# A change to a kernel

A Trainium2 kernel in Tile for eight cores. Each change is traced through the code before it is run; then its result is given, and at the end why.

## The inputs

From the reference program:

~~~python
kernel_name = 'mk_adj_preln_d1_adj_256_ff77d3'
def setup_float32(seed: int = 0):
    np.random.seed(seed)
    _w = jnp.asarray
    def _rec_inputs():
        import jax
        import jax.numpy as jnp
        _gk = jax.random.key(0)
        x = 7.22e-05 + 1 * jax.random.normal(jax.random.fold_in(_gk, 1), (64, 256, 256), jnp.float32)
        _a = jax.random.bernoulli(jax.random.fold_in(_gk, 2), 0.0625, (64, 256, 256))
        _a = jnp.logical_or(_a, jnp.swapaxes(_a, -1, -2))
        _a = jnp.logical_or(_a, jnp.eye(256, dtype=bool))
        _af = _a.astype(jnp.float32)
        adj = _af
        return x, adj
    x, adj = _rec_inputs()
    def _L0_gnn_setup():
        import jax, jax.numpy as jnp
        import numpy as np
        from jax import lax
        DIM = 256
        EPS = 1e-05
        def _bn(h, g, b, m, v):
            scale = g / jnp.sqrt(v + EPS)
            return h * scale[None, :, None] + (b - m * scale)[None, :, None]
        def _conv1d(h, w, pad):
            return lax.conv_general_dilated(h, w, window_strides=(1,), padding=[(pad, pad)], dimension_numbers=('NCH', 'OIH', 'NCH'))
        key = jax.random.key(0)
        ks = jax.random.split(key, 16)
        bs, n, d = (16, 2048, DIM)
        s = 0.05
        return {'x': jax.random.normal(ks[0], (bs, n, d), jnp.float32), 'mask': jnp.ones((bs, n, n), jnp.float32), 'w_se': jax.random.normal(ks[1], (3, d), jnp.float32) * s, 'b_se': jnp.zeros((3,), jnp.float32), 'conv1_w': jax.random.normal(ks[2], (d, d, 1), jnp.float32) * s, 'bn1_g': jnp.ones((d,), jnp.float32), 'bn1_b': jnp.zeros((d,), jnp.float32), 'bn1_m': jnp.zeros((d,), jnp.float32), 'bn1_v': jnp.ones((d,), jnp.float32), 'conv2_w': jax.random.normal(ks[3], (d, d, 17), jnp.float32) * s, 'bn2_g': jnp.ones((d,), jnp.float32), 'bn2_b': jnp.zeros((d,), jnp.float32), 'bn2_m': jnp.zeros((d,), jnp.float32), 'bn2_v': jnp.ones((d,), jnp.float32), 'w_msg': jax.random.normal(ks[4], (d, d), jnp.float32) * s, 'b_msg': jnp.zeros((d,), jnp.float32), 'w_ih': jax.random.normal(ks[5], (3 * d, 2 * d), jnp.float32) * s, 'b_ih': jnp.zeros((3 * d,), jnp.float32), 'w_hh': jax.random.normal(ks[6], (3 * d, d), jnp.float32) * s, 'b_hh': jnp.zeros((3 * d,), jnp.float32)}
    _L0_gnn_all = _L0_gnn_setup()
    _L0_gnn_in = {k: v for k, v in _L0_gnn_all.items() if k in ('w_se', 'b_se', 'conv1_w', 'bn1_g', 'bn1_b', 'bn1_m', 'bn1_v', 'conv2_w', 'bn2_g', 'bn2_b', 'bn2_m', 'bn2_v', 'w_msg', 'b_msg', 'w_ih', 'b_ih', 'w_hh', 'b_hh', )}
    del _L0_gnn_all
    return {
        "x": x,
        "adj": adj,
        "L0_gnn_w_se": _L0_gnn_in["w_se"],
        "L0_gnn_b_se": _L0_gnn_in["b_se"],
        "L0_gnn_conv1_w": _L0_gnn_in["conv1_w"],
        "L0_gnn_bn1_g": _L0_gnn_in["bn1_g"],
        "L0_gnn_bn1_b": _L0_gnn_in["bn1_b"],
        "L0_gnn_bn1_m": _L0_gnn_in["bn1_m"],
        "L0_gnn_bn1_v": _L0_gnn_in["bn1_v"],
        "L0_gnn_conv2_w": _L0_gnn_in["conv2_w"],
        "L0_gnn_bn2_g": _L0_gnn_in["bn2_g"],
        "L0_gnn_bn2_b": _L0_gnn_in["bn2_b"],
        "L0_gnn_bn2_m": _L0_gnn_in["bn2_m"],
        "L0_gnn_bn2_v": _L0_gnn_in["bn2_v"],
        "L0_gnn_w_msg": _L0_gnn_in["w_msg"],
        "L0_gnn_b_msg": _L0_gnn_in["b_msg"],
        "L0_gnn_w_ih": _L0_gnn_in["w_ih"],
        "L0_gnn_b_ih": _L0_gnn_in["b_ih"],
        "L0_gnn_w_hh": _L0_gnn_in["w_hh"],
        "L0_gnn_b_hh": _L0_gnn_in["b_hh"],
    }
def setup_inputs():
    return {k: jnp.asarray(v).astype(jnp.bfloat16) for k, v in setup_float32(0).items()}
~~~

## The kernel

This version passes the check below.

~~~python
import concourse.bass as bass
import concourse.tile as tile
from concourse import mybir
from concourse.masks import make_identity
from concourse.replica_groups import get_cc_xor_peer_info
BF = mybir.dt.bfloat16
F32 = mybir.dt.float32
ALU = mybir.AluOpType
ACTF = mybir.ActivationFunctionType
ALL = ("core_a", "core_b", "hbm")
EPS = 1e-5
def input_shard_spec():
    return {
        "x": (ALL, None, None),
        "adj": (ALL, None, None),
        "L0_gnn_conv2_w": (ALL, None, None),
    }
def kernel(tc, ins, outs):
    nc = tc.nc
    x, adj = ins["x"], ins["adj"]
    g = {k[len("L0_gnn_"):]: v for k, v in ins.items() if k.startswith("L0_gnn_")}
    out = outs[0]
    NP = 4
    from contextlib import ExitStack
    st = ExitStack()
    const = st.enter_context(tc.sbuf_pool(name="const", bufs=1))
    work = st.enter_context(tc.sbuf_pool(name="work", bufs=2))
    cst = ExitStack()
    psp = st.enter_context(tc.psum_pool(name="psp", bufs=8))
    conv = cst.enter_context(tc.sbuf_pool(name="conv", bufs=1))
    def ps(shape, dt=F32, name="ps"):
        return psp.tile(shape, dt, name=name, tag="ps")
    ev1 = const.tile([128, 256, 18], BF, name="ev1")
    ev2 = [conv.tile([128, 256, 24], BF, name="ev2%d" % i) for i in range(3)]
    pid = nc.sync.partition_id()
    ident = const.tile([128, 128], BF, name="ident")
    make_identity(nc, ident[:])
    xs = [const.tile([128, 4, 256], BF, name="xs%d" % j) for j in range(NP)]
    mk = [const.tile([128, 4, 256], BF, name="mk%d" % j) for j in range(NP)]
    def load_pair(eng, dst, src, j):
        eng.dma_start(out=dst[:].rearrange("k (b a) d -> k b (a d)", b=2), in_=src[2 * j:2 * j + 2].rearrange("b (k a) d -> k b (a d)", a=2))
    c2n = const.tile([96, 258, 17], BF, name="c2n", tag="c2n_xc")
    vb = const.tile([128, 2, 14], BF, name="vb")
    wse = const.tile([128, 2, 4], BF, name="wse")
    epsb = const.tile([128, 1], F32, name="epsb")
    junk = const.tile([128, 1], F32, name="junk")
    signs = const.tile([128, 2, 4], F32, name="signs")
    warm = const.tile([128, 512], BF, name="warm")
    wn1 = const.tile([128, 2, 256], BF, name="wn1")
    wnm = const.tile([128, 2, 256], BF, name="wnm")
    gn = const.tile([32, 3, 768], BF, name="gn")
    one0 = const.tile([128, 128], BF, name="one0")
    bmsg = const.tile([128, 256], BF, name="bmsg")
    bse = const.tile([128, 3], BF, name="bse")
    half = const.tile([128, 4], F32, name="half")
    c1 = conv.tile([128, 2, 2, 3, 8, 70], BF, name="c1")
    dT = conv.tile([128, 2, 2, 3, 8, 70], BF, name="dT")
    dS = conv.tile([128, 2, 2, 3, 8, 70], BF, name="dS")
    dD = conv.tile([128, 2, 2, 3, 8, 70], BF, name="dD")
    FG = const.tile([128, 8, 128], BF, name="FG")
    GT = const.tile([128, 8, 128], BF, name="GT")
    FT = const.tile([128, 8, 128], BF, name="FT")
    v = nc.vector
    v.memset(warm[:], 0.0)
    v.memset(one0[:], 0.0)
    v.memset(epsb[:], EPS)
    for i, c in enumerate((1.0, -1.0, 0.5, -0.5)):
        v.memset(signs[:, :, i:i + 1], c)
    v.memset(half[:], -0.5)
    def load_vec(eng, c, n):
        w = g[n][:].shape[0] // 256
        if w == 1:
            eng.dma_start(out=vb[:, :, c], in_=g[n][:].rearrange("(k p) -> p k", p=128))
        else:
            for q in range(w):
                eng.dma_start(out=vb[:, :, c + q], in_=g[n][256 * q:256 * q + 256].rearrange("(k p) -> p k", p=128))
    def load_filters(eng, j):
        to = c2n[32 * j:32 * j + 32].rearrange("p i t -> p (i t)")[:, 17 - 2 * j:17 - 2 * j + 256 * 17]
        eng.dma_start(out=to, in_=g["conv2_w"][:, :, :].rearrange("o i t -> o (i t)"))
    load_pair(nc.sync, xs[0], x, 0)
    load_filters(nc.scalar, 0)
    load_pair(nc.sync, xs[1], x, 1)
    nc.sync.dma_start(out=wn1[:], in_=g["conv1_w"][:, :, 0].rearrange("(t p) i -> p t i", p=128))
    nc.sync.dma_start(out=wnm[:], in_=g["w_msg"][:, :].rearrange("(t p) i -> p t i", p=128))
    nc.sync.dma_start(out=bmsg[:], in_=g["b_msg"][:].partition_broadcast(128))
    load_vec(nc.sync, 7, "bn2_v")
    nc.sync.dma_start(out=bse[:], in_=g["b_se"][:].partition_broadcast(128))
    load_filters(nc.sync, 1)
    load_filters(nc.sync, 2)
    for i, n in enumerate(["bn2_g", "bn2_b", "bn2_m"]):
        load_vec(nc.sync, 4 + i, n)
    load_pair(nc.sync, xs[2], x, 2)
    for lo, hi, n in ((0, 512, "w_ih"), (512, 768, "w_hh")):
        nc.sync.dma_start(out=gn[:, :, lo:hi], in_=g[n][:, :].rearrange("(g o) k -> o g k", g=3)[bass.ds(pid * 32, 32), :, :])
    load_pair(nc.sync, xs[3], x, 3)
    load_vec(nc.sync, 8, "b_ih")
    load_vec(nc.sync, 11, "b_hh")
    load_pair(nc.sync, mk[0], adj, 0)
    load_pair(nc.sync, mk[1], adj, 1)
    load_pair(nc.sync, mk[2], adj, 2)
    load_pair(nc.sync, mk[3], adj, 3)
    cc = cst.enter_context(tc.collective(
        replica_groups=[list(range(8))],
        shared_outs=[ev1[:]] + [e[:] for e in ev2], sems=4))
    ET = mybir.EngineType
    order = ExitStack()
    order.enter_context(tc.manual_schedule(engines={ET.PE, ET.Activation, ET.DVE, ET.Pool}))
    for i, n in enumerate(["bn1_v", "bn1_g", "bn1_m", "bn1_b"]):
        load_vec(nc.gpsimd, (3, 0, 2, 1)[i], n)
    for c in range(3):
        nc.gpsimd.dma_start(out=wse[:, :, c], in_=g["w_se"][c, :].rearrange("(k p) -> p k", p=128))
    def keep_warm(n):
        pwarm = ps([128, 512], F32, "pwarm")
        for _ in range(n):
            nc.tensor.matmul(pwarm[:], lhsT=one0[:], rhs=warm[:], start=True, stop=True)
    for k in range(2):
        cm = c1[:, k].rearrange("p e x b q -> p (e x b) q")
        v.memset(cm[:, :, 0:2], 0.0)
        v.memset(cm[:, :, 66:70], 0.0)
    v.memset(one0[0:1, :], 1.0)
    v.memset(FG[:], 0.0)
    v.memset(FG[:, :, 12:14], 1.0)
    v.memset(FG[:, :, 46:48], 1.0)
    v.memset(GT[:], 0.0)
    pick = const.tile([96, 2, 4, 32], BF, name="pick")
    pk = nc.gpsimd
    pk.memset(pick[:], 0.0)
    for j in range(3):
        one = ident[32 * j:32 * j + 32, 32 * j:32 * j + 32].unsqueeze(1)
        to = pick[32 * j:32 * j + 32]
        lo, hi = ((0, 3), (1, 2), (1, 4))[j]
        pk.tensor_copy(to[:, 0, lo:hi, :], one.to_broadcast([32, hi - lo, 32]))
        if j == 1:
            pk.tensor_scalar(to[:, 0, 2:3, :], one, -1.0, None, ALU.mult)
    pk.tensor_scalar(pick[:, 1], pick[:, 0], -1.0, None, ALU.mult)
    pm1 = const.tile([32, 4, 32], BF, name="pm1")
    idb = ident[:32, :32].unsqueeze(1)
    v.tensor_copy(pm1[:, 0:3, :], idb.to_broadcast([32, 3, 32]))
    v.tensor_scalar(pm1[:, 3:4, :], idb, -1.0, None, ALU.mult)
    def run(fs):
        for f in fs:
            f()
    LN = {}
    def ln_tiles(j):
        LN[j] = [work.tile(sh, F32, name=n) for sh, n in (([128, 4, 6], "stt"), ([128, 4, 2], "mv"), ([128, 4], "rs"), ([128, 4], "nb"))]
        LN[j].append(work.tile([128, 4, 256], BF, name="hp"))
    def ln_sums(j, ts=range(4)):
        for t in ts:
            v.bn_stats(LN[j][0][:, t, :], xs[j][:, t, :])
    def ln_moments(j):
        stt, mv, rs, nb, hp = LN[j]
        for t in range(4):
            v.bn_aggr(mv[:, t, :], stt[:, t, :])
    def ln_scale(j, act):
        stt, mv, rs, nb, hp = LN[j]
        if act:
            nc.scalar.activation(rs[:], mv[:, :, 1], ACTF.Sqrt, bias=epsb[:])
        else:
            v.tensor_scalar(rs[:], mv[:, :, 1], EPS, None, ALU.add)
            nc.gpsimd.tensor_tensor(rs[:], rs[:], half[:, 0:4], ALU.pow)
    def ln_shift(j):
        stt, mv, rs, nb, hp = LN[j]
        v.reciprocal(rs[:], rs[:])
        v.scalar_tensor_tensor(nb[:], mv[:, :, 0], -1.0, rs[:], ALU.mult, ALU.mult)
    def ln_rows(j, on):
        stt, mv, rs, nb, hp = LN[j]
        for t, e in on:
            if e is nc.scalar:
                e.activation(hp[:, t, :], xs[j][:, t, :], ACTF.Identity, scale=rs[:, t:t + 1], bias=nb[:, t:t + 1])
            else:
                e.tensor_scalar(hp[:, t, :], xs[j][:, t, :], mv[:, t, 0:1], rs[:, t:t + 1], ALU.subtract, ALU.mult)
    def ln_stats(j):
        ln_tiles(j)
        ln_sums(j)
        ln_moments(j)
        ln_scale(j, False)
    def ln_apply(j):
        ln_rows(j, [(t, v) for t in range(4)])
    hT = const.tile([128, 2, 2048], BF, name="hT")
    xn = const.tile([128, 2, 2048], BF, name="xn")
    xc = const.tile([128, 2, 8, 2, 128], BF, name="xc", tag="c2n_xc")
    def h_transpose(j, on=(0, 0)):
        evac = []
        for k in range(2):
            ph = ps([128, 4, 128], BF, "ph")
            for t in range(4):
                nc.tensor.transpose(ph[:, t, :], LN[j][4][:, t, k * 128:(k + 1) * 128], ident[:])
            dst, src = hT[:, k, 512 * j:512 * j + 512], ph[:].rearrange("p t q -> p (t q)")
            if on[k] == 0:
                evac.append(lambda dst=dst, src=src: nc.scalar.activation(dst, src, ACTF.Relu))
            else:
                evac.append(lambda dst=dst, src=src: v.tensor_scalar(dst, src, 0.0, None, ALU.max))
        return evac
    m2 = [conv.tile([128, 32, 2, 4, 3], BF, name="m2%d" % i) for i in range(3)]
    inc2 = []
    pcs = {}
    PLACE = ((slice(0, 3), slice(0, 3)), (slice(1, 3), slice(2, 4)), (slice(1, 4), slice(0, 3)))
    def conv_weights(X, ks=(0, 1)):
        for k in ks:
            pc = ps([128, 4, 3, 32], F32, "pc")
            terms = []
            for b in range(3):
                if X:
                    terms.append((b, slice(0, 4), 96, 6 * b, pick[:, 1]))
                t = 6 * b + (0, 1, -1)[X]
                if X and t >= 0:
                    rows = 64 if t + 4 > 16 else 96
                    terms.append((b, slice(0, 4), rows, t, pick[0:rows, 0]))
                else:
                    terms += [(b, to, 32, t + 2 * i, pm1[:, c, :]) for i, (to, c) in enumerate(PLACE) if t + 2 * i >= 0]
            for n, (b, to, rows, t, rhs) in enumerate(terms):
                nc.tensor.matmul(pc[:, to, b, :], lhsT=c2n[0:rows, 128 * k + 1:128 * k + 129, t], rhs=rhs,
                                 start=n == 0, stop=n == len(terms) - 1, skip_group_check=True)
            pcs[X, k] = pc
    def conv_weights_copy(X, ks=(0, 1), copy=nc.scalar.copy):
        for k in ks:
            copy(m2[X][:, :, k].rearrange("p o i b -> p (i b) o"), pcs[X, k][:].rearrange("p i b o -> p (i b) o"))
    def conv_weights_send(X):
        inc2.append(cc.remote_dma_broadcast_einops(ev2[X][:].rearrange("p (r o) f -> p r (o f)", r=8), m2[X][:].rearrange("p o k i b -> p (o k i b)"), remote_sem=cc.sems[1 + X], repeat="R p f -> S p R f"))
    vec = const.tile([128, 2, 14], F32, name="vec")
    s12 = const.tile([128, 2, 2], F32, name="s12")
    b12 = const.tile([128, 2, 2], F32, name="b12")
    b1, s1, b2, s2 = b12[:, :, 0:1], s12[:, :, 0:1], b12[:, :, 1:2], s12[:, :, 1:2]
    sv = const.tile([128, 2, 4], F32, name="sv")
    brz = const.tile([128, 2, 3], F32, name="brz")
    def vectors_scale(n):
        s, b, w = s12[:, :, n], b12[:, :, n], vb[:, :, 4 * n:4 * n + 4]
        return [lambda: v.reciprocal(s, s),
                lambda: v.tensor_tensor(s, s, w[:, :, 0], ALU.mult),
                lambda: v.tensor_tensor(b, s, w[:, :, 2], ALU.mult),
                lambda: v.tensor_tensor(b, w[:, :, 1], b, ALU.subtract)]
    def vectors_root(n):
        nc.scalar.activation(s12[:, :, n], vb[:, :, 4 * n + 3], ACTF.Sqrt, bias=epsb[:])
    def vectors_rest():
        v.tensor_tensor(sv[:], s2.to_broadcast([128, 2, 4]), signs[:], ALU.mult)
    w1t = const.tile([128, 2, 256], BF, name="w1t")
    wmt = const.tile([128, 2, 256], BF, name="wmt")
    def local_weights(wn, wt, copy):
        pw = ps([128, 2, 256], BF, "pw")
        for k in range(2):
            for o in range(2):
                nc.tensor.transpose(pw[:, k, o * 128:(o + 1) * 128], wn[:, o, k * 128:(k + 1) * 128], ident[:])
        return lambda: copy(wt[:], pw[:])
    m1 = const.tile([128, 32, 6, 3], BF, name="m1")
    inc1 = []
    def gate_weights():
        pg = ps([128, 6, 96], BF, "pg")
        for k in range(6):
            for q in range(3):
                nc.tensor.transpose(pg[:, k, 32 * q:32 * q + 32], gn[:, q, k * 128:(k + 1) * 128], ident[:32, :32])
        pcs["g"] = pg
    def gate_weights_send():
        pg = pcs["g"]
        nc.scalar.copy(m1[:].rearrange("p o k g -> p (k g) o"), pg[:].rearrange("p k (g o) -> p (k g) o", g=3))
        inc1.append(cc.remote_dma_broadcast_einops(ev1[:].rearrange("p (r o) f -> p r (o f)", r=8), m1[:].rearrange("p o k g -> p (o k g)"), remote_sem=cc.sems[0], repeat="R p f -> S p R f"))
    def conv1(j):
        jb = slice(2 * j, 2 * j + 2)
        evac = []
        for o in range(2):
            p1 = ps([128, 512], F32, "p1")
            for k in range(2):
                nc.tensor.matmul(p1[:], lhsT=w1t[:, k, o * 128:(o + 1) * 128], rhs=hT[:, k, 512 * j:512 * j + 512], start=k == 0, stop=k == 1)
            for e in range(2):
                evac.append(lambda o=o, e=e, p1=p1: nc.scalar.activation(
                    c1[:, o, e, 0:2, jb, 2:66], p1[:].rearrange("p (b a q e) -> p e a b q", e=2, a=2, b=2)[:, e], ACTF.Relu, bias=b1[:, o, :], scale=s1[:, o, :]))
        return evac
    CS, SS, DS, TS = (t[:].rearrange("p o e x b q -> p o e x (b q)") for t in (c1, dS, dD, dT))
    def sequence_sums(j, xs_=slice(0, 3), first=True):
        f = slice(140 * j, 140 * j + 139)
        f1 = slice(140 * j + 1, 140 * j + 140)
        cf = CS[:, :, :, :, 140 * j:140 * j + 140]
        ops = [lambda: v.tensor_tensor(cf[:, :, :, 2], cf[:, :, :, 0], cf[:, :, :, 1], ALU.add)] if first else []
        for e, fe in ((0, f), (1, f1)):
            ops.append(lambda e=e, fe=fe: v.tensor_tensor(SS[:, :, e, xs_, f], CS[:, :, 0, xs_, fe], CS[:, :, 1, xs_, f], ALU.add))
        return ops
    def sequence_taps(j):
        f = slice(140 * j, 140 * j + 139)
        f1 = slice(140 * j + 1, 140 * j + 140)
        for e in range(2):
            nc.gpsimd.tensor_tensor(TS[:, :, e, :, f], CS[:, :, e, :, f], CS[:, :, e, :, f1], ALU.subtract)
    def sequence_differences(j, e, pairs=1):
        f = slice(140 * j, 140 * (j + pairs) - 1)
        f1 = slice(140 * j + 1, 140 * (j + pairs))
        if e == 0:
            v.tensor_tensor(DS[:, :, 0, :, f], CS[:, :, 1, :, f], CS[:, :, 0, :, f], ALU.subtract)
        else:
            v.tensor_tensor(DS[:, :, 1, :, f], CS[:, :, 0, :, f1], CS[:, :, 1, :, f], ALU.subtract)
    def sequences(j):
        run(sequence_sums(j))
        sequence_taps(j)
        for e in range(2):
            sequence_differences(j, e)
    MS, SE = {}, {}
    sf = const.tile([128, 8, 3], F32, name="sf")
    def messages(j, bs=(0, 1)):
        if j not in MS:
            MS[j] = work.tile([128, 2, 2, 256], BF, name="msg")
            SE[j] = ps([128, 4, 4], F32, "pse")
        msg, pse = MS[j], SE[j]
        evac = []
        for b in bs:
            b0 = 512 * j + 256 * b
            pm = ps([128, 2, 256], F32, "pm")
            bias = bmsg[:].unsqueeze(1).to_broadcast([128, 2, 256])
            if j < 2:
                nc.tensor.matmul(pm[:], lhsT=one0[:], rhs=bias, start=True, stop=False, skip_group_check=True)
            for tt in range(2):
                for k in range(2):
                    lw = hT[:, k, b0 + 128 * tt:b0 + 128 * tt + 128]
                    nc.tensor.matmul(pm[:, tt, :], lhsT=lw, rhs=wmt[:, k, :], start=j >= 2 and k == 0, stop=k == 1, skip_group_check=True)
                    nc.tensor.matmul(pse[:, 2 * b + tt, 0:3], lhsT=lw, rhs=wse[:, k, 0:3], start=k == 0, stop=k == 1)
            if j < 2:
                evac.append(lambda b=b, pm=pm: nc.scalar.activation(msg[:, b], pm[:], ACTF.Relu))
            else:
                evac.append(lambda b=b, pm=pm, bias=bias: (v.tensor_tensor(msg[:, b], pm[:], bias, ALU.add),
                                                           nc.scalar.activation(msg[:, b], msg[:, b], ACTF.Relu)))
        return evac
    def coordinates(j):
        pse = SE[j]
        v.tensor_tensor(sf[:, 4 * (j % 2):4 * (j % 2) + 4, :], pse[:, :, 0:3], bse[:].unsqueeze(1).to_broadcast([128, 4, 3]), ALU.add)
    s2t = const.tile([128, 8, 3], F32, name="s2t")
    sq = const.tile([128, 8, 1], F32, name="sq")
    def features():
        hi, lo = FG[:, :, 32:35], FG[:, :, 35:38]
        v.tensor_tensor(s2t[:], sf[:], sf[:], ALU.mult)
        v.tensor_copy(hi, sf[:])
        v.tensor_reduce(sq[:], s2t[:], mybir.AxisListType.X, ALU.add, negate=True)
        v.tensor_tensor(lo, sf[:], hi, ALU.subtract)
        v.tensor_copy(FG[:, :, 44:45], sq[:])
        v.tensor_scalar(FG[:, :, 0:3], hi, 2.0, None, ALU.mult)
        v.tensor_scalar(FG[:, :, 3:6], hi, 2.0, None, ALU.mult)
        v.tensor_tensor(FG[:, :, 45:46], sq[:], FG[:, :, 44:45], ALU.subtract)
        v.tensor_copy(FG[:, :, 38:44], FG[:, :, 32:38])
        v.tensor_scalar(FG[:, :, 6:9], lo, 2.0, None, ALU.mult)
        v.tensor_scalar(FG[:, :, 9:12], lo, 2.0, None, ALU.mult)
        return v.tensor_copy(FG[:, :, 14:16], FG[:, :, 44:46])
    def features_transpose():
        pf = ps([128, 8, 128], BF, "pf")
        for i in range(8):
            nc.tensor.transpose(pf[:, i, :], FG[:, i, :], ident[:])
        nc.scalar.copy(FT[:], pf[:])
        v.tensor_copy(GT[0:16], FT[32:48])
    AT = {}
    def attend(j, b):
        pmk = ps([128, 2, 256], BF, "pmk")
        for a in range(2):
            mv2 = mk[j][:, 2 * b + a, :].rearrange("n (k q) -> n q k", q=2)
            for tt in range(2):
                nc.tensor.transpose(pmk[:, tt, a * 128:(a + 1) * 128], mv2[:, tt, :], ident[:])
        pd = ps([128, 2, 256], F32, "pd")
        i = 4 * (j % 2) + 2 * b
        for tt in range(2):
            nc.tensor.matmul(pd[:, tt, :], lhsT=FT[:, i + tt, :], rhs=GT[:, i:i + 2, :], start=True, stop=True)
        ex = work.tile([128, 2, 256], BF, name="ex")
        at = work.tile([128, 2, 256], BF, name="at")
        nc.scalar.activation(ex[:], pd[:], ACTF.Exp)
        v.tensor_tensor(at[:], ex[:], pmk[:], ALU.mult)
        AT[j, b] = at
    def aggregate(j, b):
        px = ps([128, 2, 256], F32, "px")
        for o in range(2):
            for tt in range(2):
                nc.tensor.matmul(px[:, o, :], lhsT=MS[j][:, b, tt, o * 128:(o + 1) * 128], rhs=AT[j, b][:, tt, :], start=tt == 0, stop=tt == 1)
        nc.scalar.copy(xn[:, :, 512 * j + 256 * b:512 * j + 256 * b + 256], px[:])
    def gate_functions():
        nc.scalar.activation(junk[:], AT[3, 1][:, 0, 0:1], ACTF.Sigmoid)
    SEQ = {0: 2, 1: 1, 2: 0}
    SHIFT = {0: ((0, -2), (1, -1), (0, 1)), 1: ((1, -2), (0, 0), (1, 1))}
    def prod(X, i, o, gp):
        pp = ps([128, 256], F32, "pp%d" % i)
        d = (dT, dS, dD, dT)[i]
        for k in range(2):
            for b in range(3):
                e, sh = SHIFT[min(i, 1)][b]
                nc.tensor.matmul(pp[:].rearrange("p (b q) -> p b q", b=4), lhsT=ev2[X][:, 128 * o:128 * o + 128, (k * 4 + i) * 3 + b],
                                 rhs=d[:, k, e, SEQ[X], 4 * gp:4 * gp + 4, sh + 2:sh + 66], start=k == 0 and b == 0, stop=k == 1 and b == 2)
        return pp
    hv = hT[:].rearrange("p o (b a q e) -> p o b a q e", a=2, e=2, q=64)
    xv = xc[:].rearrange("p o b a (q e) -> p o b a q e", e=2)
    def conv2(gp):
        gb = slice(4 * gp, 4 * gp + 4)
        def stt_(o, out_, psum, si, in1):
            v.scalar_tensor_tensor(out_[:], psum[:], sv[:, o, si:si + 1], in1[:], ALU.mult, ALU.add)
        acc = [{n: conv.tile([128, 256], F32, name="acc%s%d" % (n, o)) for n in ("s", "M0", "M1")} for o in range(2)]
        for o in range(2):
            pp = prod(0, 1, o, gp)
            nc.scalar.activation(acc[o]["s"][:], pp[:], ACTF.Copy, scale=sv[:, o, 2:3])
            yield
        for o in range(2):
            pp = prod(0, 2, o, gp)
            stt_(o, acc[o]["M0"], pp, 2, acc[o]["s"])
            stt_(o, acc[o]["M1"], pp, 3, acc[o]["s"])
            yield
        for o in range(2):
            pp = prod(0, 0, o, gp)
            stt_(o, acc[o]["M0"], pp, 0, acc[o]["M0"])
            yield
            pp = prod(0, 3, o, gp)
            stt_(o, acc[o]["M1"], pp, 1, acc[o]["M1"])
            yield
        for X in (1, 2):
            a = X - 1
            for o in range(2):
                U = conv.tile([128, 256], F32, name="U", bufs=3)
                V = conv.tile([128, 256], F32, name="V", bufs=3)
                pp = prod(X, 1, o, gp)
                stt_(o, U, pp, 2, acc[o]["M0"])
                stt_(o, V, pp, 2, acc[o]["M1"])
                yield
                pp = prod(X, 2, o, gp)
                stt_(o, U, pp, 2, U)
                stt_(o, V, pp, 3, V)
                for c, W in ((0, U), (1, V)):
                    wv = W[:].rearrange("p (b q) -> p b q", b=4)
                    nc.gpsimd.tensor_tensor(wv, wv, hv[:, o, gb, a, :, c], ALU.add)
                yield
                for i, si, c, W in ((0, 0, 0, U), (3, 1, 1, V)):
                    pp = prod(X, i, o, gp)
                    stt_(o, W, pp, si, W)
                    nc.scalar.activation(xv[:, o, gb, a, :, c], W[:].rearrange("p (b q) -> p b q", b=4), ACTF.Relu, bias=b2[:, o, :])
                    yield
    keep_warm(7)
    ln_tiles(0)
    ln_tiles(1)
    ln_sums(0)
    ln_moments(0)
    ln_scale(0, True)
    conv_weights(0)
    ln_sums(1, (0,))
    ln_shift(0)
    ln_rows(0, [(0, v), (3, nc.scalar), (1, v), (2, v)])
    vectors_root(0)
    w1_copy = local_weights(wn1, w1t, v.tensor_copy)
    keep_warm(2)
    h0 = h_transpose(0, (0, 1))
    wm_copy = local_weights(wnm, wmt, v.tensor_copy)
    w1_copy()
    scale1 = vectors_scale(0)
    scale1.pop(0)()
    ln_sums(1, (1,))
    scale1.pop(0)()
    run(h0)
    wm_copy()
    run(scale1)
    ln_sums(1, (2, 3))
    ln_moments(1)
    conv_weights_copy(0)
    conv_weights_send(0)
    p10 = conv1(0)
    run(p10[:2])
    ln_scale(1, True)
    p10[2]()
    ln_shift(1)
    ln_rows(1, [(0, v), (3, nc.scalar), (1, v), (2, v)])
    p10[3]()
    vectors_root(1)
    m0 = messages(0)
    run(m0)
    conv_weights(1, (0,))
    conv_weights_copy(1, (0,), v.tensor_copy)
    coordinates(0)
    h1 = h_transpose(1, (1, 1))
    run(h1)
    conv_weights(1, (1,))
    conv_weights_copy(1, (1,))
    p11 = conv1(1)
    scale2 = vectors_scale(1)
    for f in sequence_sums(0):
        f()
        scale2.pop(0)()
    sequence_taps(0)
    run(p11)
    sequence_differences(0, 0)
    run(scale2)
    vectors_rest()
    m1_ = messages(1)
    conv_weights(2)
    run(sequence_sums(1, slice(2, 3)))
    sequence_differences(1, 0)
    sequence_differences(0, 1, 2)
    run(sequence_sums(1, slice(0, 2), False))
    run(m1_)
    conv_weights_send(1)
    conv_weights_copy(2)
    sequence_taps(1)
    conv_weights_send(2)
    nc.scalar.activation(junk[:], epsb[:], ACTF.Exp)
    coordinates(1)
    v.tensor_copy(vec[:, :, 4:14], vb[:, :, 4:14])
    v.tensor_tensor(brz[:], vec[:, :, 8:11], vec[:, :, 11:14], ALU.add)
    last = features().ins
    order.close()
    order.enter_context(tc.manual_schedule(engines={ET.PE, ET.Pool}))
    def arrive(X):
        cc.wait_inc(cc.sems[1 + X], inc2[X], acquire=[ev2[X][:]])
    for X in range(3):
        arrive(X)
    def later(f, *a):
        with tc.issue_after(last):
            f(*a)
    pieces = [
        None,
        lambda: later(ln_stats, 2),
        None,
        features_transpose,
        None,
        lambda: later(ln_stats, 3),
        lambda: (gate_weights(), gate_weights_send()),
        lambda: attend(0, 0),
        lambda: (attend(0, 1), later(ln_apply, 2)),
        None,
        lambda: aggregate(0, 0),
        lambda: (aggregate(0, 1), run(h_transpose(2)), later(ln_apply, 3)),
        lambda: attend(1, 0),
        lambda: run(conv1(2)),
        lambda: (aggregate(1, 0), attend(1, 1), sequences(2)),
        lambda: run(h_transpose(3)),
        lambda: (aggregate(1, 1), run(messages(2))),
        lambda: run(conv1(3)),
        lambda: run(messages(3)),
        lambda: sequences(3),
        lambda: (coordinates(2), coordinates(3), features()),
        None,
        None,
        None,
        None,
        None,
        None,
        features_transpose,
        None,
        None,
        None,
        lambda: attend(2, 0),
        lambda: attend(2, 1),
        None,
        lambda: (aggregate(2, 0), attend(3, 0)),
        lambda: (aggregate(2, 1), attend(3, 1), gate_functions()),
        None,
        lambda: aggregate(3, 0),
        lambda: aggregate(3, 1),
    ]
    for gp in range(2):
        for _ in conv2(gp):
            piece = pieces.pop(0) if pieces else None
            if piece:
                piece()
    assert not pieces
    cc.wait_inc(cc.sems[0], inc1[0], acquire=[ev1[:]])
    cst.close()
    units = [(t, 2) for t in range(0, 12, 2)] + [(t, 1) for t in range(12, 16)]
    outp = st.enter_context(tc.sbuf_pool(name="outp", bufs=2, reuse_waits="tile"))
    ob = [outp.tile([128, 7, 256 * T], BF, name="ob%d" % i, bufs=1) for i, (t0, T) in enumerate(units)]
    cc = st.enter_context(tc.collective(replica_groups=[list(range(8))], shared_outs=[o[:] for o in ob], sems=len(units)))
    xf = xc[:].rearrange("p o b a q -> p o (b a q)")
    ov = out[:, :, :].rearrange("(r q) (k a) d -> k r q (a d)", q=8, a=2)
    def rows_of(ranks, batch, t, T):
        return ov[:, ranks, batch, 256 * t:256 * (t + T)]
    def wg(kt, gate, o):
        return ev1[:, 128 * o:128 * o + 128, kt * 3 + gate]
    def to_rank0(logical):
        return get_cc_xor_peer_info(logical, logical % 8)
    def send(i, om):
        t0, T = units[i]
        for arm in tc.SwitchCoreId([ET.Pool, ET.SP], n=128):
            rank = arm.logical % 8
            if rank:
                to = to_rank0(arm.logical)
                cc.remote_dma(ob[i][:, rank - 1, :], om[:].rearrange("p t d -> p (t d)"), remote_sem=cc.sems[i],
                              pid=to.peer_pid, routing_id=to.peer_routing_id, dma_engine_mask=to.peer_dma_mask)
            else:
                total = sum(bin(to_rank0(arm.logical + r).peer_dma_mask).count("1") for r in range(1, 8))
                if i == 0:
                    cc.wait_entry_barrier(synchronizes=[o[:] for o in ob])
                cc.wait_inc(cc.sems[i], total, acquire=[ob[i][:]])
                for t in range(t0, t0 + T, 2):
                    w = min(T, 2)
                    nc.sync.dma_start(out=rows_of(slice(1, 8), t // 2, t % 2, w), in_=ob[i][:, :, 256 * (t - t0):256 * (t - t0 + w)])
    order.close()
    order.enter_context(tc.manual_schedule(engines={ET.PE, ET.Activation, ET.DVE, ET.Pool, ET.SP}))
    late = []
    pos, oms = {}, {}
    GATE_KT = {"r": (0, (4, 5, 2, 3, 0, 1)), "hn": (2, (4, 5)), "in": (2, (2, 3, 0, 1)), "z": (1, (4, 5, 2, 3, 0, 1))}
    def gate_tiles(shape):
        return {n: outp.tile(shape, F32 if n == "t1" else BF, name="g" + n) for n in ("r", "z", "t1", "n", "d", "u")}
    def gate_mm(to, name, o, cs, between=None):
        gate, kts = GATE_KT[name]
        src = (xf[:, 0, cs], xf[:, 1, cs], xn[:, 0, cs], xn[:, 1, cs], hT[:, 0, cs], hT[:, 1, cs])
        for n, kt in enumerate(kts):
            if between and n == 3:
                between()
            nc.tensor.matmul(to, lhsT=wg(kt, gate, o), rhs=src[kt], start=n == 0, stop=n == len(kts) - 1)
    def finish_late():
        while late:
            late.pop(0)()
    def gate_chunk(t0, o):
        cs = slice(128 * t0, 128 * t0 + 256)
        T = gate_tiles([128, 256])
        pr, phn, pin, pz = (ps([128, 256], F32, "p" + n) for n in ("r", "hn", "in", "z"))
        gate_mm(pr[:], "r", o, cs)
        nc.scalar.activation(T["r"][:], pr[:], ACTF.Sigmoid, bias=brz[:, o, 0:1])
        gate_mm(phn[:], "hn", o, cs)
        v.scalar_tensor_tensor(T["t1"][:], phn[:], vec[:, o, 13:14], T["r"][:], ALU.add, ALU.mult)
        gate_mm(pin[:], "in", o, cs)
        v.tensor_tensor(T["t1"][:], pin[:], T["t1"][:], ALU.add)
        nc.scalar.activation(T["n"][:], T["t1"][:], ACTF.Tanh, bias=vec[:, o, 10:11])
        gate_mm(pz[:], "z", o, cs)
        if t0 or not o:
            finish_late()
        v.tensor_tensor(T["d"][:], hT[:, o, cs], T["n"][:], ALU.subtract)
        nc.scalar.activation(T["z"][:], pz[:], ACTF.Sigmoid, bias=brz[:, o, 1:2])
        v.tensor_tensor(T["d"][:], T["d"][:], T["z"][:], ALU.mult)
        nc.gpsimd.tensor_tensor(T["u"][:], T["d"][:], T["n"][:], ALU.add)
        def finish():
            i = t0 // 2
            if i not in pos:
                pos[i] = ps([128, 2, 256], BF, "po")
            for t in range(2):
                nc.tensor.transpose(pos[i][:, t, o * 128:(o + 1) * 128], T["u"][:, 128 * t:128 * t + 128], ident[:])
            if o:
                finish_unit(i)
        late.append(finish)
    def gate_block(t, final):
        cs = slice(128 * t, 128 * t + 128)
        i = units.index((t, 1))
        T = gate_tiles([128, 2, 128])
        pr, phn, pin = (ps([128, 2, 128], F32, "p" + n) for n in ("r", "hn", "in"))
        pz = [ps([128, 128], F32, "pz") for o in range(2)]
        for o in range(2):
            gate_mm(pr[:, o], "r", o, cs)
        for o in range(2):
            nc.scalar.activation(T["r"][:, o], pr[:, o], ACTF.Sigmoid, bias=brz[:, o, 0:1])
            gate_mm(phn[:, o], "hn", o, cs)
        for o in range(2):
            gate_mm(pin[:, o], "in", o, cs)
        gate_mm(pz[0][:], "z", 0, cs)
        for o in range(2):
            v.scalar_tensor_tensor(T["t1"][:, o], phn[:, o], vec[:, o, 13:14], T["r"][:, o], ALU.add, ALU.mult)
            v.tensor_tensor(T["t1"][:, o], pin[:, o], T["t1"][:, o], ALU.add)
            nc.scalar.activation(T["n"][:, o], T["t1"][:, o], ACTF.Tanh, bias=vec[:, o, 10:11])
            if not o:
                nc.scalar.activation(T["z"][:, 0], pz[0][:], ACTF.Sigmoid, bias=brz[:, 0, 1:2])
        finish_late()
        gate_mm(pz[1][:], "z", 1, cs)
        nc.scalar.activation(T["z"][:, 1], pz[1][:], ACTF.Sigmoid, bias=brz[:, 1, 1:2])
        if final:
            pos[i] = [ps([128, 1, 128], F32, "po") for o in range(2)]
            for o in range(2):
                to = pos[i][o][:, 0]
                v.tensor_tensor(T["d"][:, o], hT[:, o, cs], T["n"][:, o], ALU.subtract)
                v.tensor_tensor(T["d"][:, o], T["d"][:, o], T["z"][:, o], ALU.mult)
                nc.tensor.matmul(to, lhsT=ident[:], rhs=xs[t // 4][:, t % 4, 128 * o:128 * o + 128], start=True, stop=False)
                nc.tensor.matmul(to, lhsT=T["n"][:, o], rhs=ident[:], start=False, stop=False)
                nc.tensor.matmul(to, lhsT=T["d"][:, o], rhs=ident[:], start=False, stop=True)
            finish_unit(i)
            return
        v.tensor_tensor(T["d"][:], hT[:, :, cs], T["n"][:], ALU.subtract)
        v.tensor_tensor(T["d"][:], T["d"][:], T["z"][:], ALU.mult)
        nc.gpsimd.tensor_tensor(T["u"][:], T["d"][:], T["n"][:], ALU.add)
        def finish():
            pos[i] = ps([128, 1, 256], BF, "po")
            for o in range(2):
                nc.tensor.transpose(pos[i][:, 0, o * 128:(o + 1) * 128], T["u"][:, o], ident[:])
            finish_unit(i)
        late.append(finish)
    def finish_unit(i):
        u0, W = units[i]
        om = outp.tile([128, W, 256], BF, name="om%d" % i, bufs=1)
        if isinstance(pos[i], list):
            for copy, o in ((nc.scalar.copy, 0), (v.tensor_copy, 1)):
                copy(om[:, :, 128 * o:128 * o + 128], pos[i][o][:])
        else:
            v.tensor_tensor(om[:], pos[i][:], xs[u0 // 4][:, u0 % 4:u0 % 4 + W, :], ALU.add)
        if W > 1:
            dst = out[u0 // 2:u0 // 2 + W // 2].rearrange("b (k a) d -> k b (a d)", a=2)
            nc.sync.dma_start(out=dst, in_=om[:].rearrange("k (b a) d -> k b (a d)", a=2))
        else:
            nc.sync.dma_start(out=rows_of(0, u0 // 2, u0 % 2, 1), in_=om[:, 0, :])
        send(i, om)
    for t0 in range(0, 12, 2):
        for o in range(2):
            gate_chunk(t0, o)
    for t in range(12, 16):
        gate_block(t, t == 15)
    order.close()
    st.close()
~~~

## The check

Each version is built for the chip and then run in the instruction-level simulator with its race detector on. The run must end, and the outputs must be finite and agree with the reference within bounds. A version can fail by a data race, a semaphore race, a deadlock, NaN or inf, wrong values, a read of memory that it has not written, or a refusal by the build. The simulator fills memory that was never written with NaN and refuses most reads of bytes that still belong to an earlier tile. Tile gives a tile its slot at its first write; tiles of one tag take their slots in the order in which the code first writes them, while other ready work may be reordered; a deadlock over slots is found when the kernel is built.

## Change 1, to the kernel above

~~~diff
--- before.py
+++ after.py
@@ -292,6 +292,11 @@
             sequence_differences(j, e)
     MS, SE = {}, {}
     sf = const.tile([128, 8, 3], F32, name="sf")
+    bias = bmsg[:].unsqueeze(1).to_broadcast([128, 2, 256])
+    def messages_bias(j, b):
+        nc.gpsimd.tensor_tensor(MS[j][:, b], MS[j][:, b], bias, ALU.add)
+    def messages_relu(j, b):
+        nc.scalar.activation(MS[j][:, b], MS[j][:, b], ACTF.Relu)
     def messages(j, bs=(0, 1)):
         if j not in MS:
             MS[j] = work.tile([128, 2, 2, 256], BF, name="msg")
@@ -301,19 +306,15 @@
         for b in bs:
             b0 = 512 * j + 256 * b
             pm = ps([128, 2, 256], F32, "pm")
-            bias = bmsg[:].unsqueeze(1).to_broadcast([128, 2, 256])
-            if j < 2:
-                nc.tensor.matmul(pm[:], lhsT=one0[:], rhs=bias, start=True, stop=False, skip_group_check=True)
             for tt in range(2):
                 for k in range(2):
                     lw = hT[:, k, b0 + 128 * tt:b0 + 128 * tt + 128]
-                    nc.tensor.matmul(pm[:, tt, :], lhsT=lw, rhs=wmt[:, k, :], start=j >= 2 and k == 0, stop=k == 1, skip_group_check=True)
+                    nc.tensor.matmul(pm[:, tt, :], lhsT=lw, rhs=wmt[:, k, :], start=k == 0, stop=k == 1, skip_group_check=True)
                     nc.tensor.matmul(pse[:, 2 * b + tt, 0:3], lhsT=lw, rhs=wse[:, k, 0:3], start=k == 0, stop=k == 1)
             if j < 2:
-                evac.append(lambda b=b, pm=pm: nc.scalar.activation(msg[:, b], pm[:], ACTF.Relu))
+                evac.append(lambda b=b, pm=pm: nc.scalar.copy(msg[:, b], pm[:]))
             else:
-                evac.append(lambda b=b, pm=pm, bias=bias: (v.tensor_tensor(msg[:, b], pm[:], bias, ALU.add),
-                                                           nc.scalar.activation(msg[:, b], msg[:, b], ACTF.Relu)))
+                evac.append(lambda b=b, pm=pm: (v.tensor_tensor(msg[:, b], pm[:], bias, ALU.add), messages_relu(j, b)))
         return evac
     def coordinates(j):
         pse = SE[j]
@@ -431,7 +432,6 @@
     ln_rows(0, [(0, v), (3, nc.scalar), (1, v), (2, v)])
     vectors_root(0)
     w1_copy = local_weights(wn1, w1t, v.tensor_copy)
-    keep_warm(2)
     h0 = h_transpose(0, (0, 1))
     wm_copy = local_weights(wnm, wmt, v.tensor_copy)
     w1_copy()
@@ -501,17 +501,19 @@
     pieces = [
         None,
         lambda: later(ln_stats, 2),
-        None,
+        lambda: (messages_bias(0, 0), messages_relu(0, 0)),
         features_transpose,
-        None,
+        lambda: (messages_bias(0, 1), messages_relu(0, 1)),
         lambda: later(ln_stats, 3),
         lambda: (gate_weights(), gate_weights_send()),
+        lambda: (messages_bias(1, 0), messages_relu(1, 0)),
         lambda: attend(0, 0),
         lambda: (attend(0, 1), later(ln_apply, 2)),
-        None,
+        lambda: (messages_bias(1, 1), messages_relu(1, 1)),
         lambda: aggregate(0, 0),
         lambda: (aggregate(0, 1), run(h_transpose(2)), later(ln_apply, 3)),
         lambda: attend(1, 0),
+        None,
         lambda: run(conv1(2)),
         lambda: (aggregate(1, 0), attend(1, 1), sequences(2)),
         lambda: run(h_transpose(3)),
@@ -520,8 +522,6 @@
         lambda: run(messages(3)),
         lambda: sequences(3),
         lambda: (coordinates(2), coordinates(3), features()),
-        None,
-        None,
         None,
         None,
         None,
@@ -632,25 +632,27 @@
             gate_mm(phn[:, o], "hn", o, cs)
         for o in range(2):
             gate_mm(pin[:, o], "in", o, cs)
-        gate_mm(pz[0][:], "z", 0, cs)
+        for o in range(2):
+            gate_mm(pz[o][:], "z", o, cs)
         for o in range(2):
             v.scalar_tensor_tensor(T["t1"][:, o], phn[:, o], vec[:, o, 13:14], T["r"][:, o], ALU.add, ALU.mult)
             v.tensor_tensor(T["t1"][:, o], pin[:, o], T["t1"][:, o], ALU.add)
-            nc.scalar.activation(T["n"][:, o], T["t1"][:, o], ACTF.Tanh, bias=vec[:, o, 10:11])
-            if not o:
-                nc.scalar.activation(T["z"][:, 0], pz[0][:], ACTF.Sigmoid, bias=brz[:, 0, 1:2])
+        nc.scalar.activation(T["n"][:, 0], T["t1"][:, 0], ACTF.Tanh, bias=vec[:, 0, 10:11])
+        for o in range(2):
+            nc.scalar.activation(T["z"][:, o], pz[o][:], ACTF.Sigmoid, bias=brz[:, o, 1:2])
+        nc.scalar.activation(T["n"][:, 1], T["t1"][:, 1], ACTF.Tanh, bias=vec[:, 1, 10:11])
         finish_late()
-        gate_mm(pz[1][:], "z", 1, cs)
-        nc.scalar.activation(T["z"][:, 1], pz[1][:], ACTF.Sigmoid, bias=brz[:, 1, 1:2])
         if final:
             pos[i] = [ps([128, 1, 128], F32, "po") for o in range(2)]
             for o in range(2):
-                to = pos[i][o][:, 0]
-                v.tensor_tensor(T["d"][:, o], hT[:, o, cs], T["n"][:, o], ALU.subtract)
-                v.tensor_tensor(T["d"][:, o], T["d"][:, o], T["z"][:, o], ALU.mult)
-                nc.tensor.matmul(to, lhsT=ident[:], rhs=xs[t // 4][:, t % 4, 128 * o:128 * o + 128], start=True, stop=False)
-                nc.tensor.matmul(to, lhsT=T["n"][:, o], rhs=ident[:], start=False, stop=False)
-                nc.tensor.matmul(to, lhsT=T["d"][:, o], rhs=ident[:], start=False, stop=True)
+                nc.tensor.matmul(pos[i][o][:, 0], lhsT=ident[:], rhs=xs[t // 4][:, t % 4, 128 * o:128 * o + 128], start=True, stop=False)
+            for o in range(2):
+                v.tensor_scalar(T["u"][:, o], T["z"][:, o], -1.0, 1.0, ALU.mult, ALU.add)
+                v.tensor_tensor(T["z"][:, o], T["z"][:, o], hT[:, o, cs], ALU.mult)
+                nc.tensor.matmul(pos[i][o][:, 0], lhsT=T["z"][:, o], rhs=ident[:], start=False, stop=False)
+            for o in range(2):
+                v.tensor_tensor(T["d"][:, o], T["u"][:, o], T["n"][:, o], ALU.mult)
+                nc.tensor.matmul(pos[i][o][:, 0], lhsT=T["d"][:, o], rhs=ident[:], start=False, stop=True)
             finish_unit(i)
             return
         v.tensor_tensor(T["d"][:], hT[:, :, cs], T["n"][:], ALU.subtract)
~~~

### Trace

1. Hunks, in order.
   - H1: a shared AP `bias` over `bmsg`, plus `messages_bias` (Pool, in place on `MS[j][:, b]`) and `messages_relu` (Activation, in place).
   - H2: in `messages`, the `one0` bias matmul goes, `start` becomes `k == 0`, j<2 evacuates with `nc.scalar.copy`, and j>=2 calls `messages_relu`.
   - H3: `keep_warm(2)` goes, so one tag-"ps" tile fewer.
   - H4: four bias/relu pieces enter, Nones move, and `features_transpose` and later pieces must keep their places.
   - H5: `gate_block` runs both z products before the t1 work, reorders tanh and sigmoid, and in the final block uses x + z*h + (1-z)*n with `T["u"]`.

2. H1, operands. `MS[j][:, b]` is [128, 2, 256] bf16 in SBUF; `bias` is [128, 2, 256] with a zero middle step, also in SBUF. Pool touches no PSUM here, which is the limit the Trainium skill's PSUM page sets for GpSimd. Writer of `bmsg`: `nc.sync.dma_start(out=bmsg[:]...)`, ahead of every use. The name `bias` is bound in the kernel scope before `messages` is called, and `messages` no longer assigns it locally, so no unbound local arises. The lambda's `j` is the argument of that call and does not drift.

3. H2, PSUM bits. Does `start` on the second half of `pm` spoil the first? `pm` is 2 x 256 fp32 = 2048 bytes, one bank. Order for tt=0: k=0 start, k=1 add; both complete the half. Then tt=1, k=0 clears the bank's bits but not its data, and k=1 adds onto columns 256-511, whose bits its own k=0 set. No matmul returns to columns 0-255, so the sums stay. `pse` lies in another tile and thus another bank; its four groups also run k=0, k=1 back to back. With the bias matmul gone, the first write of `pm` still precedes that of `pse`, so the slot order is kept.

4. H2 with H4: does every raw message get its bias and relu before it is used? Raw copies for j=0 and 1 are run by `run(m0)` and `run(m1_)`. New pieces, numbered from 1: 2 ln 2; 3 bias(0,0); 4 features_transpose; 5 bias(0,1); 6 ln 3; 7 gates; 8 bias(1,0); 9 attend(0,0); 10 attend(0,1); 11 bias(1,1); 12 aggregate(0,0); 13 aggregate(0,1); 14 attend(1,0); 15 None; 16 conv1(2); 17 aggregate(1,0), attend(1,1), sequences(2); 18 h_transpose(3); 19 aggregate(1,1), messages(2); 20 conv1(3); 21 messages(3); 22 sequences(3); 23 coordinates and features; 24-27 None; 28 features_transpose. Pairs 3/12, 5/13, 8/17, 11/19: each half is treated before its reader. Tile tracks copy, add, relu, matmul as accesses to one tile, so the scheduler cannot let Activation run a relu before Pool's add.

5. Piece count. conv2 yields 2 + 2 + 4 + 2*2*4 = 24 per gp, 48 in all. The old list has 39 entries; the edits add two (bias(1,0) and a None) and drop two Nones, and the other three new bodies replace Nones: 39 again. `assert not pieces` holds.

6. Do the later positions starve `conv2(1)`? Its first `prod` is traced after piece 24. It reads pairs 2 and 3 of dT, dS, dD; the last writer is `sequences(3)`, piece 22. Its `hv` reads need hT for j=2 and 3: pieces 13 and 18. Both come first. `features()` at 23 rewrites FG after the piece 4 transpose, and piece 28 rewrites FT and GT after attend(1,1) at 17 and before attend(2,0). The order is sound.

7. Pool order. Pool is manual here. bias(0,0) waits for an Activation copy traced in the section before and for the `bmsg` load; bias(1,1) likewise. Neighbours are the `wv` adds of conv2, waiting on DVE, the pow of `ln_scale`, and the send of `gate_weights_send`. Nothing these adds wait for is behind them on Pool. Each add stays within its own partitions, so no cross-core read appears. Slots of "msg" (2): MS[2] takes MS[0]'s after aggregate(0,1) at 13; MS[3] takes MS[1]'s after aggregate(1,1) at 19, earlier than messages(3) at 21.

8. H3, slots. First PSUM tiles are now pwarm, pc, pc, pw, ph, ph, pw, p1, p1. Even under a strict ring of eight, the ninth needs only pwarm, the tenth (pse 0) needs the first pc, copied by `conv_weights_copy(0)` already, and the eighteenth (second p1 of conv1(1)) needs pse 0, read by `coordinates(0)` before it. No reader used `pwarm`, so no reader's wait disappears with it. In the second section pse 2 and pse 3 both live from pieces 19 and 21 to 23. Slots come from the free pool, so those two hold two of eight; `pm`, `p1` and `pp` each have a reader in their own step that does not depend on later PE work.

9. H5, slots. In `gate_block` 12, pr, phn, pin, pz0, pz1 are five tiles; pos[5] is a sixth, opened in gate_chunk(10, 1) and closed by `finish_late()`. That is within eight. For t=15: five, po of t=14, then two final po tiles, eight in all, and pr was read by sigmoid already. PE's pz1 product waits on nothing traced later.

10. H5, Activation order: tanh n0, sigmoid z0, sigmoid z1, tanh n1. Inputs are t1 from DVE and pz from PE, both traced before. Every half of n and z has a write before `T["d"]` or the final lines read it. The r sigmoids are untouched.

11. H5, final block. The residual matmul starts each of two banks; z*h adds; d adds with `stop=True`. Interleaving o=0 and o=1 is between different banks, so neither start clears the other's bits. `T["u"]` is read from z before the in-place `T["z"] * hT`, on the same engine with Tile's wait. lhsT is [128 features, 128 tokens] and ident transposes it, giving tokens by features. z*h + (1-z)*n equals n + z*(h-n); bf16 rounding is of the earlier size.

12. Does first writing `T["u"]` at t=15 block? Tag "gu" has 2 slots: t=14's tile was read by the `finish_late()` just above, and t=13's during t=14. Free; no new tag, so no SBUF growth.

13. Weighing. No fault stands. The riskiest new access is Pool's in-place add on `MS[j][:, b]` between the raw copy and `aggregate`; trace order 3/12 to 11/19 with Tile's tracking closes it. The reordered pz1 slot is second and fits in eight. The forecast is a pass.

Verdict before the run: it passes the check (chance of passing: 88 in 100).

### Result

The version passed the check.

## Why change 1 passed

A near version read memory that it had not written, or went out of bounds:

~~~text
concourse.bass_interp.WorkerFailure: Worker process crashed during simulation: 1 (exit code 1), 2 (exit code 1), 3 (exit code 1), 4 (exit code 1), 5 (exit code 1), 6 (exit code 1), 7 (exit code 1), 8 (exit code 1)
Worker 1 raised RuntimeError: Attempt to read data for psum tensor pz_2549 (id: 171) accessed memory that's potentially conflicting with
- phn_2507 (line 32, id: 163)
(The other workers' errors are in this exception's `raised`, and on stderr.)
~~~

From that version to this one:

~~~diff
--- before.py
+++ after.py
@@ -633,5 +633,6 @@
         for o in range(2):
             gate_mm(pin[:, o], "in", o, cs)
-        gate_mm(pz[0][:], "z", 0, cs)
+        for o in range(2):
+            gate_mm(pz[o][:], "z", o, cs)
         for o in range(2):
             v.scalar_tensor_tensor(T["t1"][:, o], phn[:, o], vec[:, o, 13:14], T["r"][:, o], ALU.add, ALU.mult)
@@ -641,5 +642,4 @@
             nc.scalar.activation(T["z"][:, o], pz[o][:], ACTF.Sigmoid, bias=brz[:, o, 1:2])
         nc.scalar.activation(T["n"][:, 1], T["t1"][:, 1], ACTF.Tanh, bias=vec[:, 1, 10:11])
-        gate_mm(pz[1][:], "z", 1, cs)
         finish_late()
         if final:
~~~

The place most easily broken is `gate_block`, where both sigmoids of `z` now come before the second tanh. Tile gives `pz[1]` its slot only at its first write, so `gate_mm(pz[1][:], "z", 1, cs)` must be traced before `nc.scalar.activation(T["z"][:, o], pz[o][:], ...)`. Here `for o in range(2): gate_mm(pz[o][:], "z", o, cs)` comes ahead of the t1 work, so each `pz` holds its finished product when read.

The near version wrote only `pz[0]` there and left the `pz[1]` product after the second tanh, while the sigmoid loop already read both. Its run refused a read of `pz_2549` that met `phn_2507`, both in tag "ps". `pz_2549` is the unwritten `pz[1]`: no other tile of that name in the near version is read before its product is traced, and the differing lines move exactly its producer. That a slot comes at the first write, and that most reads of bytes still belonging to an earlier tile are refused, are rules of the check.

The new in-place accesses to `MS` hold too: `messages_bias` then `messages_relu` precede each `aggregate` of pairs 0 and 1 (pieces 3/12, 5/13, 8/17, 11/19), and Tile orders the accesses to one tile. In `pm`, each half is finished before the next `start`; the Trainium skill's PSUM page says a start clears bits, not data.

On a chip. No chip run of this version is shown, and a pass in the simulator leaves that open.

The trace in hindsight. The forecast was right. Step 10 decided it: "pz from PE, both traced before" is the order the near version lacked; step 9 added that eight slots suffice.

Step 8 is false in "the tenth (pse 0)": slots come at the first write, and `pm` is written before `pse`, as step 3 says, so the tenth is `pm` and the eleventh `pse`. Also false is that the eighteenth "needs pse 0": in a ring of eight it needs the tenth, `pm`; pse 0 falls to the nineteenth. Both are read before that, so the conclusion stands.

The piece count (39), 24 yields per `gp` and eight tiles at t=15 recount correctly. The result settles the slot and piece-order doubts in the simulator.

To carry over. When an evacuation of a PSUM tile is moved earlier, check that every matmul of the product that it reads, the last one too, is traced before the moved read, for every index of the loop that reads it.
